# Graph-attention kernel: threshold that selects the general path, and the split of step units between the Scalar and Vector engines

A Trainium2 kernel in raw Bass, reviewed for correctness before it was run.

## The reference

~~~python
import numpy as np
import jax
import jax.numpy as jnp
def _softmax(x, axis=-1):
    return jax.nn.softmax(x, axis=axis)
def _gelu(x):
    return jax.nn.gelu(x, approximate=True)
def _silu(x):
    return jax.nn.silu(x)
def _sigmoid(x):
    return jax.nn.sigmoid(x)
def _layernorm(x, axis=-1, eps=1e-05):
    m = jnp.mean(x, axis=axis, keepdims=True)
    v = jnp.var(x, axis=axis, keepdims=True)
    return (x - m) / jnp.sqrt(v + eps)
def _scatter_add(tgt, idx, src, axis=0):
    return tgt.at[idx].add(src)
def _segment_sum(src, seg, n):
    return jax.ops.segment_sum(src, seg, n)
kernel_name = 'mk_adj_preln_d1_adj_r2_c8da03'
def setup_inputs(seed: int=0):
    np.random.seed(seed)
    _w = jnp.asarray
    def _rec_inputs():
        import jax
        import jax.numpy as jnp
        _gk = jax.random.key(seed)
        x = -0.006082 + 1.001 * jax.random.normal(jax.random.fold_in(_gk, 1), (8192, 64), jnp.float32)
        _a = jax.random.bernoulli(jax.random.fold_in(_gk, 2), 0.000488281, (8192, 8192))
        adj = _a.astype(jnp.int32)
        return (x, adj)
    x, adj = _rec_inputs()
    def _L0_gnn_setup():
        import jax, jax.numpy as jnp
        import numpy as np
        ALPHA = 0.2
        NEG_INF = -9000000000000000.0
        key = jax.random.key(seed)
        k1, k2, k3, k4 = jax.random.split(key, 4)
        N, F_IN, F_OUT = (512, 64, 64)
        h = jax.random.normal(k1, (N, F_IN), dtype=jnp.float32)
        adj = jax.random.randint(k2, (N, N), 0, 2, dtype=jnp.int32)
        lim_W = 1.414 * np.sqrt(6.0 / (F_IN + F_OUT))
        W = jax.random.uniform(k3, (F_IN, F_OUT), minval=-lim_W, maxval=lim_W, dtype=jnp.float32)
        lim_a = 1.414 * np.sqrt(6.0 / (2 * F_OUT + 1))
        a = jax.random.uniform(k4, (2 * F_OUT, 1), minval=-lim_a, maxval=lim_a, dtype=jnp.float32)
        return {'h': h, 'adj': adj, 'W': W, 'a': a}
    _L0_gnn_all = _L0_gnn_setup()
    _L0_gnn_in = {k: v for k, v in _L0_gnn_all.items() if k in ('W', 'a')}
    del _L0_gnn_all
    return {'x': x, 'adj': adj, 'L0_gnn_W': _L0_gnn_in['W'], 'L0_gnn_a': _L0_gnn_in['a']}
def reference(x, adj, L0_gnn_W, L0_gnn_a):
    import jax
    import jax.numpy as jnp
    def _L0_gnn_ref(h, adj, W, a):
        import jax, jax.numpy as jnp
        import numpy as np
        ALPHA = 0.2
        NEG_INF = -9000000000000000.0
        F_OUT = W.shape[1]
        Wh = h @ W
        a1, a2 = (a[:F_OUT, 0], a[F_OUT:, 0])
        e = (Wh @ a1)[:, None] + (Wh @ a2)[None, :]
        e = jax.nn.leaky_relu(e, negative_slope=ALPHA)
        scores = jnp.where(adj > 0, e, jnp.float32(NEG_INF))
        attention = jax.nn.softmax(scores, axis=1)
        h_prime = attention @ Wh
        return jax.nn.elu(h_prime)
    h = jnp.maximum(_layernorm(x, axis=-1), 0.0)
    x = x + _L0_gnn_ref(h, adj, L0_gnn_W, L0_gnn_a)
    return x
_drawn_inputs = setup_inputs
def setup_inputs(seed=0):
    import zlib
    import numpy as np
    out = dict(_drawn_inputs(seed))
    spreads = {}
    factors = {}
    for name, (base, spread) in spreads.items():
        noise = np.random.default_rng([zlib.crc32(name.encode()), seed]).standard_normal(out[name].shape)
        drawn = base * np.exp(spread * noise) if base else spread * noise
        out[name] = jnp.asarray(drawn.astype(out[name].dtype))
    for name, factor in factors.items():
        out[name] = (out[name] * factor).astype(out[name].dtype)
    return out
~~~

## The kernel before

This version passed the check below.

Parts that the change does not touch are left out, as marked.

~~~python
from contextlib import ExitStack
import concourse.bass as bass
from concourse import mybir
ALU = mybir.AluOpType
ACT = mybir.ActivationFunctionType
AX = mybir.AxisListType
F32 = mybir.dt.float32
BF16 = mybir.dt.bfloat16
F16 = mybir.dt.float16
I32 = mybir.dt.int32
P = 128
ALPHA = 0.2
EPS = 1e-5
BIG = 2.0 ** 40
TOP = 2.0 ** 15
LEAST = 2.0 ** 60
SPLIT = 2.0 ** 11
MASKED = -4.5e16
def build_gat(nc, x, adj, W, a, out, s_nodes):
    N, F = x.shape
    FE = F + 1
    FX = F + 2
    FP = 2 * FE
    JB = N // P
    K = 8
    G = JB // K
    WI = P * K
    KE = K // 2
    WU = WI
    UC = 2
    CJ = UC * P
    RC = 4
    TB = 2
    RU = 4
    BU = RC * UC
    QG = JB // BU
    AS = (0, 2, 3, 5, 6)
    VS = [u for u in range(BU) if u not in AS]
    DN = (1, 5)
    NS = 3
    NA = (2 * K + NS - 1) // NS
    LEAD = RU - 1
    NR = 4
    RR = JB // NR
    PR = RR // 2
    HP = PR // 2
    assert JB % BU == 0 and JB % K == 0 and BU % RU == 0 and 2 * F == P and HP % 2 == 0 and TB + NA == 8
    ctx = ExitStack()
    with ctx:
        def sb(name, shape, dt=F32):
            return ctx.enter_context(nc.sbuf_tensor(name, shape, dt))
        def sem(name):
            return ctx.enter_context(nc.semaphore(name))
        adj_ring = sb("adj_ring", [P, RC, K, CJ], I32)
        san = sb("san", [P, RC, K, CJ], BF16)
        srow = sb("srow", [P, N])
        Wh = sb("Wh", [P, JB, FX])
        V = sb("V", [P, JB, 3 * FP], F16)
        rings = sb("rings", [P, 2 * RU + BU, WU], BF16)
        mask = rings[:, 0:RU]
        up = rings[:, RU:2 * RU]
        step = rings[:, 2 * RU:2 * RU + BU]
        flat = rings[:, :, :].rearrange("p r w -> p (r w)").bitcast(F32)
        xh = flat[:, 0:JB * F].rearrange("p (r f) -> p r f", f=F)
        sq = san[:, :, :, :].rearrange("p s k j -> p (s k j)").bitcast(F32).rearrange("p (r f) -> p r f", f=F)
        hT = V[:, :, :].rearrange("p j v -> p (j v)")[:, 0:2 * (JB // 2) * P].bitcast(F32)
        ident = sb("ident", [P, P])
        identb = sb("identb", [P, P], BF16)
        ones = sb("ones", [P, P])
        zerob = sb("zerob", [P, NS * FP], BF16)
        W2 = sb("W2", [P, F])
        WT = sb("WT", [F, P])
        WT2 = sb("WT2", [F, F])
# ... lines 74 to 79 left out
        ext2 = sb("ext2", [3, 1])
        extd = sb("extd", [3, 3])
        lim = sb("lim", [P, 8])
        uu = sb("uu", [P, 4, JB])
        nt = sb("nt", [P, JB])
# ... lines 85 to 88 left out
        flag = sb("flag", [P, 1], I32)
        pool_mem = sb("pool_mem", [P, 4 * BU * FE])
        Y = pool_mem[:, :].rearrange("p (b h r f) -> p b h r f", b=2, h=2, f=FE)
        tree = pool_mem[:, 0:JB // 2 * F].rearrange("p (j f) -> p j f", f=F)
        acc_sb = pool_mem[:, 0:2 * K * FP]
        wh_sum = sb("wh_sum", [P, F])
        sT = sb("sT", [JB, P])
        tot = sb("tot", [P, FE])
        xg = sb("xg", [P, KE, F])
        parts = sb("parts", [P, KE, 2, FE])
        sums = sb("sums", [P, KE, FE])
        fixd = sb("fixd", [P, KE, FE])
        lone = sb("lone", [P, KE])
        rden = sb("rden", [P, KE])
        hp = sb("hp", [P, KE, F])
        neg = sb("neg", [P, KE, F])
        res = sb("res", [P, KE, F])
        psum = ctx.enter_context(nc.psum_tensor("psum", [P, 8, 512], F32))
        adjT = [psum[:, s, :].bitcast(BF16) for s in range(TB)]
        sum_bank = [psum[:, TB + b, :] for b in range(NA)]
        total_ps = sum_bank[NA - 1][:, FP:FP + F]
        spare = adj_ring[:, :, :, :].rearrange("p s k j -> p (s k j)").bitcast(F32)
        hT_ps = [psum[:, 0:2, :], psum[:, 2:4, :]]
        Wh_ps = [psum[:, 4:6, :], psum[:, 6:8, :]]
        half = [psum[:, 0:4, :], psum[:, 4:8, :]]
        s_x = [sem(f"x_loaded_{b}") for b in range(NR)]
        s_w = sem("weights_loaded")
# ... lines 116 to 137 left out
        s_ext = sem("extrema_step")
        s_extp = sem("extrema_product")
        s_lim = sem("limits_ready")
        s_norm = sem("norms_of_W_step")
# ... lines 142 to 177 left out
        ONE = 1
        STEPS = 9
# ... lines 180 to 182 left out
        TSTEPS = 11
        cuts = [2 * K * FE, K * FE, K * FE, K * F, K * F, K * F, K * F]
        at = [sum(cuts[:i]) for i in range(len(cuts) + 1)]
        lparts = spare[:, at[0]:at[1]].rearrange("p (k f) -> p k f", f=FE)
        lsum, lfix = [spare[:, at[i]:at[i + 1]].rearrange("p (k f) -> p k f", f=FE) for i in (1, 2)]
        lx, lhp, lneg, lres = [spare[:, at[i]:at[i + 1]].rearrange("p (k f) -> p k f", f=F) for i in (3, 4, 5, 6)]
        llone, lrden = spare[:, at[7]:at[7] + K], spare[:, at[7] + K:at[7] + 2 * K]
        def pair(c):
            return hT[:, c * P:(c + 1) * P]
        with nc.Block() as block:
            @block.sync
            def _(sp):
# ... lines 195 to 221 left out
                sp.wait_ge(s_xl, 32)
            @block.gpsimd
            def _(pool):
                pool.sem_inc(s_fix, ONE)
                nc.gpsimd.memset(ident[:, :], 0.0).then_inc(s_id0, 1)
                nc.gpsimd.memset(identb[:, :], 0.0).then_inc(s_id0, 1)
                nc.gpsimd.memset(ones[:, :], 1.0).then_inc(s_const, 1)
                nc.gpsimd.memset(zerob[:, :], 0.0).then_inc(s_const, 1)
                nc.gpsimd.memset(Wx[:, :], 0.0).then_inc(s_const, 1)
                nc.gpsimd.memset(eps[:, :], EPS).then_inc(s_const, 1)
                nc.gpsimd.memset(tot[:, F:FE], float(N)).then_inc(s_const, 1)
                nc.gpsimd.memset(ext[:, 2:3], 0.0).then_inc(s_const, 1)
                pool.wait_ge(s_id0, 2)
                for m in (ident, identb):
                    nc.gpsimd.affine_select(out=m[:, :], in_=m[:, :], compare_op=ALU.not_equal, fill=1.0, base=0,
                                            pattern=[[-1, P]], channel_multiplier=1).then_inc(s_const, 1)
                pool.wait_ge(s_const, 8)
                pool.wait_ge(s_w, 48)
                nc.gpsimd.tensor_copy(Wx[0:F, 0:F], W2[0:F, :]).then_inc(s_Wcopy, 1)
                nc.gpsimd.tensor_copy(Wx[F:P, FX:FX + F], W2[F:P, :]).then_inc(s_Wcopy, 1)
                pool.wait_ge(s_us, 1)
                for r in range(QG):
                    b = slice(r * BU, (r + 1) * BU)
                    for h in range(2):
                        if r == 0 and h == 0:
                            continue
                        if r >= 2:
                            pool.wait_ge(s_lo[h], r - 1)
                        nc.gpsimd.tensor_tensor(Y[:, r % 2, h, :, 0:F], Wh[:, b, 0:F],
                                                uu[:, 2 + h, b].unsqueeze(2).to_broadcast([P, BU, F]), ALU.mult)
                        nc.gpsimd.tensor_copy(Y[:, r % 2, h, :, F], uu[:, 2 + h, b]).then_inc(s_Y[h], 1)
                for h in range(2):
                    pool.wait_ge(s_lo[h], QG)
                nc.gpsimd.tensor_tensor(tree[:, :, :], Wh[:, 0:JB // 2, 0:F], Wh[:, JB // 2:JB, 0:F],
                                        ALU.add).then_inc(s_tree, 1)
                w, n = JB // 4, 1
                while w >= 1:
                    pool.wait_ge(s_tree, n)
                    nc.gpsimd.tensor_tensor(tree[:, 0:w, :] if w > 1 else wh_sum[:, :].unsqueeze(1), tree[:, 0:w, :],
                                            tree[:, w:2 * w, :], ALU.add).then_inc(s_tree, 1)
                    w, n = w // 2, n + 1
                pool.wait_ge(s_ab, 1)
                nc.gpsimd.tensor_scalar(ab[:, :, :, 1], ab[:, :, :, 0], 1.0 / SPLIT, None, ALU.mult).then_inc(s_ab4, 1)
                pool.wait_ge(s_ab4, 1)
                for c in range(2 * (G - 1)):
                    def after(k):
                        pool.wait_ge(s_fix, ONE + c * STEPS + k)
                    pool.dma_start(xg[:, :, :], x_v[c]).then_inc(s_xg, 16)
                    for v in s_evac:
                        pool.wait_ge(v, ONE + c // 2 + 1)
                    mine = acc_sb[:, c % 2 * KE * 2 * FP:(c % 2 + 1) * KE * 2 * FP]
                    acc_v = mine.rearrange("p (k f) -> p k f", f=FE)
                    nc.gpsimd.tensor_tensor(acc_v, acc_v, ab[:, c * KE:(c + 1) * KE].rearrange("p k s h -> p (k s h)")
                                            .unsqueeze(2).to_broadcast([P, 4 * KE, FE]), ALU.mult).then_inc(s_fix, 1)
                    after(1)
                    acc_h = mine.rearrange("p (k h f) -> p k h f", h=2, f=FE)
                    nc.gpsimd.tensor_tensor(parts[:, :, :, :].rearrange("p k s f -> p (k s) f"), acc_h[:, :, 0],
                                            acc_h[:, :, 1], ALU.add).then_inc(s_fix, 1)
                    after(2)
                    nc.gpsimd.tensor_tensor(sums[:, :, :], parts[:, :, 0], parts[:, :, 1], ALU.add).then_inc(s_fix, 1)
                    after(3)
                    nc.gpsimd.tensor_scalar(lone[:, :], sums[:, :, F], 0.0, None, ALU.is_equal).then_inc(s_fix, 1)
                    after(4)
                    nc.gpsimd.tensor_tensor(fixd[:, :, :], lone[:, :].unsqueeze(2).to_broadcast([P, KE, FE]),
                                            tot[:, :].unsqueeze(1).to_broadcast([P, KE, FE]), ALU.mult).then_inc(s_fix, 1)
                    after(5)
                    nc.gpsimd.tensor_tensor(fixd[:, :, :], fixd[:, :, :], sums[:, :, :], ALU.add).then_inc(s_fix, 1)
                    pool.wait_ge(s_rden, c + 1)
                    nc.gpsimd.tensor_tensor(hp[:, :, :], fixd[:, :, 0:F], rden[:, :].unsqueeze(2).to_broadcast([P, KE, F]),
                                            ALU.mult).then_inc(s_fix, 1)
                    after(7)
                    nc.gpsimd.tensor_scalar(neg[:, :, :], hp[:, :, :], 0.0, None, ALU.min).then_inc(s_neg, 1)
                    nc.gpsimd.tensor_scalar(hp[:, :, :], hp[:, :, :], 0.0, -1.0, ALU.max, ALU.add).then_inc(s_fix, 1)
                    after(8)
                    pool.wait_ge(s_xg, 16 * c + 16)
                    nc.gpsimd.tensor_tensor(hp[:, :, :], hp[:, :, :], xg[:, :, :], ALU.add).then_inc(s_fix, 1)
                    after(STEPS)
                    pool.wait_ge(s_exp, c + 1)
                    if c:
                        pool.wait_ge(s_out, 16 * c)
                    nc.gpsimd.tensor_tensor(res[:, :, :], hp[:, :, :], neg[:, :, :], ALU.add).then_inc(s_res, 1)
                    pool.wait_ge(s_res, c + 1)
                    pool.dma_start(out_v[c], res[:, :, :]).then_inc(s_out, 16)
                pool.wait_ge(s_out, 16 * 2 * (G - 1))
            @block.scalar
            def _(act):
                for v in s_san:
                    act.sem_inc(v, ONE)
                for v in s_evac[:NA // 2]:
                    act.sem_inc(v, ONE)
                for h in range(2):
                    act.dma_start(W2[h * F:(h + 1) * F, :], W).then_inc(s_w, 16)
                with nc.allow_non_contiguous_dma(reason="128 numbers"):
                    act.dma_start(a_sb[:, :], a.rearrange("(c f) o -> f (c o)", c=2)).then_inc(s_w, 16)
                def squares(b):
                    r = slice(b * RR, (b + 1) * RR)
                    act.wait_ge(s_xc, b + 1)
                    nc.scalar.activation(sq[:, r], xh[:, r], ACT.Square).then_inc(s_sq, 1)
                def copy_hT(b):
                    act.wait_ge(s_hT, b + 1)
                    nc.scalar.activation(hT[:, b * PR * P:(b + 1) * PR * P].rearrange("p (b w) -> p b w", b=2),
                                         hT_ps[b % 2], ACT.Relu).then_inc(s_hTc, 1)
                def deviation(b):
                    r = slice(b * RR, (b + 1) * RR)
                    act.wait_ge(s_var, b + 1)
                    nc.scalar.activation(stat[:, 3, r], stat[:, 2, r], ACT.Sqrt, bias=eps[:, :],
                                         scale=1.0 / F).then_inc(s_std, 1)
                act.wait_ge(s_wp, 1)
                nc.scalar.activation(WT[:, :], psum[0:F, 7, 0:P], ACT.Copy).then_inc(s_wt, 1)
                squares(0)
                act.wait_ge(s_wp, 2)
                act.wait_ge(s_Wcopy, 2)
                nc.scalar.activation(Wx[0:F, F:FX], psum[0:F, 7, P:P + 2], ACT.Copy).then_inc(s_wx, 1)
                nc.scalar.activation(Wx[F:P, FX + F:2 * FX], psum[F:P, 7, P:P + 2], ACT.Copy).then_inc(s_wx, 1)
                copy_hT(0)
                act.wait_ge(s_const, 8)
# ... lines 338 to 344 left out
                act.wait_ge(s_sTp, 1)
                nc.scalar.activation(sT[:, :], psum[0:JB, 1, 0:P], ACT.Copy).then_inc(s_sT, 1)
                act.wait_ge(s_lim, 1)
                t_all = Wh[:, :, F + 1]
                nc.scalar.activation(uu[:, 0], t_all, ACT.Exp, bias=lim[:, 3:4]).then_inc(s_u, 1)
                nc.scalar.activation(uu[:, 1], t_all, ACT.Exp, bias=lim[:, 4:5], scale=ALPHA).then_inc(s_u, 1)
                nc.scalar.activation(bt[:, :], t_all, ACT.Copy, scale=BIG).then_inc(s_small, 1)
                def high_parts(r):
                    b = slice(r * BU, (r + 1) * BU)
                    for h in range(2):
                        if r == 0 and h == 0:
                            act.wait_ge(s_Y0, 1)
                        else:
                            act.wait_ge(s_Y[h], r + h)
                        nc.scalar.activation(V[:, b, 2 * h * FP:2 * h * FP + FE], Y[:, r % 2, h], ACT.Copy,
                                             scale=1.0 / SPLIT).then_inc(s_hi[h], 1)
                high_parts(0)
                act.wait_ge(s_yy, 2)
                nc.scalar.activation(ab[:, :, :, 0], yy[:, :, :], ACT.Exp).then_inc(s_ab, 1)
                nc.scalar.activation(umin[:, :], lim[:, 1:2], ACT.Exp, bias=lim[:, 3:4], scale=-1.0)\
                    .then_inc(s_umin, 1)
                def prepare(m, g, q, parts_of=None):
                    for s in range(RC):
                        mine = [u for u in range(UC * s, UC * (s + 1)) if u in AS]
                        if mine:
                            act.wait_ge(s_up, m * BU + mine[-1] + 1)
# ... lines 371 to 378 left out
                def copy_sums(g):
                    act.wait_ge(s_group, g + 1)
                    act.wait_ge(s_fix, ONE + g * 2 * STEPS)
                    for b in range(NA // 2):
                        nc.scalar.activation(acc_sb[:, b * NS * FP:(b + 1) * NS * FP], sum_bank[b][:, 0:NS * FP],
# ... lines 384 to 409 left out
            def _(dve):
# ... lines 411 to 414 left out
                def centre(b):
# ... lines 416 to 418 left out
                    dve.wait_ge(s_sum, b + 1)
                    nc.vector.tensor_scalar(stat[:, 1, r], stat[:, 0, r], -1.0 / F, None, ALU.mult).then_inc(s_nm, 1)
                    dve.wait_ge(s_nm, b + 1)
                    nc.vector.tensor_tensor(xh[:, r], xh[:, r], stat[:, 1, r].unsqueeze(2).to_broadcast([P, RR, F]),
                                            ALU.add).then_inc(s_xc, 1)
                def variance(b):
# ... lines 425 to 427 left out
                def copy_Wh(b):
# ... lines 429 to 432 left out
                    for i in range(2):
                        r = slice(b * RR + i * 2 * HP, b * RR + (i + 1) * 2 * HP)
                        dve.wait_ge(s_Wh, 2 * b + i + 1)
                        nc.vector.tensor_tensor(Wh[:, r, :].rearrange("p (b j) f -> p b j f", b=2),
                                                Wh_ps[i][:, :, 0:HP * FX].rearrange("p b (j f) -> p b j f", f=FX),
                                                stat[:, 4, r].rearrange("p (b j) -> p b j", b=2).unsqueeze(3)
                                                .to_broadcast([P, 2, HP, FX]), ALU.mult).then_inc(s_Whc, 1)
                centre(0)
                centre(1)
                variance(0)
                centre(2)
                variance(1)
                copy_Wh(0)
                centre(3)
                variance(2)
                copy_Wh(1)
                variance(3)
                dve.wait_ge(s_wt, 1)
                nc.vector.tensor_tensor(WT2[:, :], WT[:, 0:F], WT[:, 0:F], ALU.mult).then_inc(s_norm, 1)
                dve.wait_ge(s_norm, 1)
                nc.vector.reduce_sum(norm2[:, :], WT2[:, :], axis=AX.X).then_inc(s_norm, 1)
                copy_Wh(2)
                copy_Wh(3)
                dve.wait_ge(s_Whc, 2 * NR)
                t_all = Wh[:, :, F + 1]
                nc.vector.tensor_reduce(ext[:, 0:1], t_all, AX.X, ALU.max).then_inc(s_ext, 1)
                nc.vector.tensor_reduce(ext[:, 1:2], t_all, AX.X, ALU.min).then_inc(s_ext, 1)
                dve.wait_ge(s_ext, 2)
                nc.vector.tensor_scalar(ext[:, 1:2], ext[:, 1:2], -1.0, None, ALU.mult).then_inc(s_ext, 1)
                dve.wait_ge(s_extp, 1)
                nc.vector.tensor_reduce(ext2[:, 0:1], psum[0:3, 0, 0:P], AX.X, ALU.max).then_inc(s_ext, 1)
                dve.wait_ge(s_ext, 4)
                nc.vector.tensor_scalar(extd[:, :], ident[0:3, 0:3], ext2[:, 0:1], None, ALU.mult).then_inc(s_ext, 1)
                dve.wait_ge(s_extp, 2)
                nc.vector.tensor_copy(lim[:, 0:3], psum[:, 0, P:P + 3]).then_inc(s_ext, 1)
                dve.wait_ge(s_ext, 6)
                nc.vector.tensor_scalar(lim[:, 3:4], lim[:, 0:1], -1.0, None, ALU.mult)
                nc.vector.tensor_scalar(lim[:, 4:5], lim[:, 0:1], -ALPHA, None, ALU.mult)
                nc.vector.tensor_scalar(lim[:, 5:6], lim[:, 2:3], 1.0, 1.0 / (TOP * SPLIT), ALU.max, ALU.mult).then_inc(s_lim, 1)
                dve.wait_ge(s_lim, 1)
                nc.vector.reciprocal(lim[:, 6:7], lim[:, 5:6]).then_inc(s_lim, 1)
                dve.wait_ge(s_u, 2)
                dve.wait_ge(s_lim, 2)
                nc.vector.tensor_scalar(uu[:, 2:4], uu[:, 0:2], lim[:, 6:7], None, ALU.mult).then_inc(s_us, 1)
                dve.wait_ge(s_us, 1)
                r = slice(0, BU)
                nc.vector.tensor_tensor(Y[:, 0, 0, :, 0:F], Wh[:, r, 0:F],
                                        uu[:, 2, r].unsqueeze(2).to_broadcast([P, BU, F]), ALU.mult)
                nc.vector.tensor_copy(Y[:, 0, 0, :, F], uu[:, 2, r]).then_inc(s_Y0, 1)
                def low_parts(r):
                    b = slice(r * BU, (r + 1) * BU)
                    for h in range(2):
                        o = 2 * h * FP
                        dve.wait_ge(s_hi[h], r + 1)
                        nc.vector.scalar_tensor_tensor(out=V[:, b, o + FE:o + FP], in0=V[:, b, o:o + FE],
                                                       scalar=-SPLIT, in1=Y[:, r % 2, h], op0=ALU.mult, op1=ALU.add)\
                            .then_inc(s_lo[h], 1)
                    dve.wait_ge(s_lo[1], r + 1)
                    nc.vector.tensor_scalar(V[:, b, FP:2 * FP], V[:, b, 2 * FP:3 * FP], -1.0, None,
                                            ALU.mult).then_inc(s_V, 1)
                s_all = Wh[:, :, F]
                nc.vector.tensor_scalar(yy[:, :, 0], s_all, lim[:, 0:1], 1 - ALPHA, ALU.add, ALU.mult).then_inc(s_yy, 1)
                dve.wait_ge(s_yy, 1)
                nc.vector.tensor_scalar(yy[:, :, 1], yy[:, :, 0], -1.0, 0.0, ALU.mult, ALU.min).then_inc(s_ext, 1)
                dve.wait_ge(s_ext, 7)
                nc.vector.tensor_scalar(yy[:, :, 0], yy[:, :, 0], 0.0, None, ALU.min).then_inc(s_yy, 1)
                nc.vector.tensor_scalar(nt[:, :], Wh[:, :, F + 1], -1.0, None, ALU.mult).then_inc(s_ext, 1)
                low_parts(0)
                dve.wait_ge(s_umin, 1)
                nc.vector.tensor_scalar(flag[:, :], umin[:, :], lim[:, 6:7], LEAST * SPLIT, ALU.mult, ALU.is_lt)\
                    .then_inc(s_flag, 1)
                dve.wait_ge(s_srow0, 16)
                dve.wait_ge(s_ext, 8)
                dve.wait_ge(s_hT, NR)
                def take_up(m, u):
                    dve.wait_ge(s_mask, TB + m * BU + u + 1)
                    if u in AS:
                        dve.wait_ge(s_stepA, m * len(AS) + AS.index(u) + 1)
                    else:
                        dve.wait_ge(s_stepV, m * len(VS) + VS.index(u) + 1)
# ... lines 513 to 529 left out
                def copy_sums(g):
                    dve.wait_ge(s_group, g + 1)
                    dve.wait_ge(s_fix, ONE + g * 2 * STEPS)
                    for b in range(NA // 2, NA):
                        w = min(NS * FP, 2 * K * FP - b * NS * FP)
                        nc.vector.tensor_copy(acc_sb[:, b * NS * FP:b * NS * FP + w], sum_bank[b][:, 0:w])\
                            .then_inc(s_evac[b], 1)
                    nc.vector.tensor_copy(tot[:, 0:F], total_ps).then_inc(s_evac[NA], 1)
                def masks(g, first, bodies):
                    with dve.Fori(first, first + bodies) as q:
# ... lines 540 to 542 left out
                def invert(c):
                    dve.wait_ge(s_fix, ONE + c * STEPS + 6)
                    nc.vector.reciprocal(rden[:, :], fixd[:, :, F]).then_inc(s_rden, 1)
                for q in range(QG):
                    for u in range(BU):
# ... lines 548 to 569 left out
                last = slice((G - 1) * K, G * K)
                acc_v = acc_sb.rearrange("p (k f) -> p k f", f=FE)
                nc.vector.tensor_tensor(acc_v, acc_v, ab[:, last].rearrange("p k s h -> p (k s h)").unsqueeze(2)
                                        .to_broadcast([P, 4 * K, FE]), ALU.mult).then_inc(s_tail, 1)
                after(1)
                acc_h = acc_sb.rearrange("p (k h f) -> p k h f", h=2, f=FE)
                nc.vector.tensor_tensor(lparts, acc_h[:, :, 0], acc_h[:, :, 1], ALU.add).then_inc(s_tail, 1)
                after(2)
# ... lines 578 to 581 left out
                after(4)
                nc.vector.tensor_tensor(lfix, llone.unsqueeze(2).to_broadcast([P, K, FE]),
                                        tot[:, :].unsqueeze(1).to_broadcast([P, K, FE]), ALU.mult).then_inc(s_tail, 1)
                after(5)
                nc.vector.tensor_tensor(lfix, lfix, lsum, ALU.add).then_inc(s_tail, 1)
                after(6)
                nc.vector.reciprocal(lrden, lfix[:, :, F]).then_inc(s_tail, 1)
                after(7)
                nc.vector.tensor_tensor(lhp, lfix[:, :, 0:F], lrden.unsqueeze(2).to_broadcast([P, K, F]),
                                        ALU.mult).then_inc(s_tail, 1)
                after(8)
                nc.vector.tensor_scalar(lneg, lhp, 0.0, None, ALU.min).then_inc(s_tail, 1)
                nc.vector.scalar_tensor_tensor(out=lhp, in0=lhp, scalar=0.0, in1=lx, op0=ALU.max,
                                               op1=ALU.add).then_inc(s_tail, 1)
                after(10)
                dve.wait_ge(s_lneg, 1)
                nc.vector.scalar_tensor_tensor(out=lres, in0=lneg, scalar=-1.0, in1=lhp, op0=ALU.add,
                                               op1=ALU.add).then_inc(s_tail, 1)
            @block.tensor
            def _(pe):
                for v in s_T + s_P:
                    pe.sem_inc(v, ONE)
                pe.wait_ge(s_w, 48)
                pe.wait_ge(s_const, 8)
                nc.tensor.transpose(psum[0:F, 7, 0:P], W2[:, :], ident[:, :]).then_inc(s_wp, 1)
                pe.wait_ge(s_wt, 1)
                nc.tensor.matmul(psum[:, 7, P:P + 2], WT[:, :], a_sb[:, :], start=True, stop=True).then_inc(s_wp, 1)
                def transpose_round(b):
                    pe.wait_ge(s_xc, b + 1)
                    if b >= 2:
                        pe.wait_ge(s_hTc, b - 1)
                    for c in range(PR):
                        r = 2 * (b * PR + c)
                        last = nc.tensor.transpose(hT_ps[b % 2][:, c // 4, (c % 4) * P:(c % 4 + 1) * P],
                                                   xh[:, r:r + 2, :].rearrange("p r f -> p (r f)"), ident[:, :])
                    last.then_inc(s_hT, 1)
                def Wh_half_rounds(b):
                    pe.wait_ge(s_hTc, b + 1)
                    for i in range(2):
                        if b:
                            pe.wait_ge(s_Whc, 2 * b + i - 1)
                        for c in range(HP):
                            last = nc.tensor.matmul(Wh_ps[i][:, c // (HP // 2), (c % (HP // 2)) * 2 * FX:
                                                             (c % (HP // 2) + 1) * 2 * FX],
                                                    pair(b * PR + i * HP + c), Wx[:, :], start=True, stop=True)
                        last.then_inc(s_Wh, 1)
                transpose_round(0)
                pe.wait_ge(s_wx, 2)
                for b in range(NR):
                    if b + 1 < NR:
                        transpose_round(b + 1)
                    Wh_half_rounds(b)
                pe.wait_ge(s_Whc, 2 * NR)
                nc.tensor.transpose(psum[0:JB, 1, 0:P], Wh[:, :, F], ident[:, :]).then_inc(s_sTp, 1)
                pe.wait_ge(s_ext, 3)
                pe.wait_ge(s_sq2, 1)
                nc.tensor.transpose(psum[0:3, 0, 0:P], ext[:, :], ident[:, :]).then_inc(s_extp, 1)
                pe.wait_ge(s_ext, 5)
                nc.tensor.matmul(psum[:, 0, P:P + 3], ones[0:3, :], extd[:, :], start=True, stop=True).then_inc(s_extp, 1)
                def transpose_unit(m, u):
                    if u % UC == 0:
                        pe.wait_ge(s_san[u // UC], ONE + m + 1)
                    pe.wait_ge(s_mask, m * BU + u + 1)
                    for k in range(K):
                        c = u % UC
                        last = nc.tensor.transpose(adjT[u % TB][:, k * P:(k + 1) * P],
                                                   san[:, u // UC, k, c * P:(c + 1) * P], identb[:, :])
                    last.then_inc(s_T[u], 1)
                def add_to_sums(i, n, edges, values):
                    done = 0
                    while done < n:
                        b, c = (i + done) // NS, (i + done) % NS
                        w = min(n - done, NS - c)
                        inst = nc.tensor.matmul(sum_bank[b][:, c * FP:(c + w) * FP], edges,
                                                values[:, done * FP:(done + w) * FP], start=False, stop=False,
                                                skip_group_check=True)
                        done += w
                    return inst
                def multiply_unit(m, u, q):
                    if u == 0:
                        pe.wait_ge(s_V, q + 1)
                    if u in DN:
                        pe.wait_ge(s_down, m * len(DN) + DN.index(u) + 1)
                    else:
                        pe.wait_ge(s_up, BU + m * BU + u + 1)
                    v = V[:, bass.ds(q * BU + u, 1), :].rearrange("p o v -> p (o v)")
                    for k in range(K):
                        mask_k = mask[:, u % RU, k * P:(k + 1) * P]
                        up_k = up[:, u % RU, k * P:(k + 1) * P]
                        add_to_sums(2 * k + 1, 1, mask_k, v[:, 2 * FP:3 * FP])
                        last = add_to_sums(2 * k, 1 if u in DN else 2, up_k, v[:, 0:2 * FP])
                    last.then_inc(s_P[u % RU], 1)
                def body(m, q, last=False):
                    for u in range(BU):
                        if u + LEAD < BU:
# ... lines 677 to 680 left out
                def open_group(g):
                    for b in range(NA):
                        pe.wait_ge(s_evac[b], ONE + g)
                        if b == NA - 1:
                            pe.wait_ge(s_evac[NA], ONE + g)
                        nc.tensor.matmul(sum_bank[b][:, 0:NS * FP], identb[:, :], zerob[:, :], start=True, stop=False,
                                         skip_group_check=True)
                def close_group():
                    pe.wait_ge(s_tree, 6)
                    nc.tensor.matmul(total_ps, ones[:, :], wh_sum[:, :], start=False, stop=True,
                                     skip_group_check=True).then_inc(s_group, 1)
                pe.wait_ge(s_lim, 1)
                pe.wait_ge(s_sT, 1)
                for u in range(LEAD):
# ... lines 695 to 701 left out
                with pe.Fori(0, QG - 1) as q:
                    body((G - 1) * QG + q, q)
                body(G * QG - 1, QG - 1, last=True)
                close_group()
        A = adj_ring[:, :, :, :].rearrange("p s k j -> p (s k j)")
        score = flat
        trow = srow
        whole = V[:, :, :].rearrange("p j v -> p (j v)").bitcast(F32)
        Wh1 = whole[:, 0:JB * FE].rearrange("p (j f) -> p j f", f=FE)
        probT = whole[:, JB * FE:JB * FE + N]
        xt, hpt, negt, rest = xg[:, 0], hp[:, 0], neg[:, 0], res[:, 0]
        rdent, rowmax = rden[:, 0:1], lone[:, 0:1]
        acc1 = psum[:, 0, 0:FE]
        Q = N // NR
        DSTEPS = 9
# ... lines 717 to 735 left out
        with nc.Block() as general:
# ... lines 737 to 765 left out
            def _(dve):
                with dve.If(needed(dve)):
# ... lines 768 to 772 left out
                    nc.vector.tensor_copy(Wh1[:, :, 0:F], Wh[:, :, 0:F]).then_inc(g_even, 1)
                    nc.vector.memset(Wh1[:, :, F:FE], 1.0).then_inc(g_even, 1)
                    dve.wait_ge(g_even, 2)
                    dve.wait_ge(g_odd, 2)
                    with dve.Fori(0, JB) as i:
# ... lines 778 to 781 left out
                        dve.wait_ge(g_read, ONE + i + 1)
                        nc.vector.tensor_scalar(score, score, -1.0, -MASKED, ALU.add, ALU.mult).then_inc(g_dve, 1)
                        after(1)
                        nc.vector.tensor_tensor(score, score, trow[:, :], ALU.add).then_inc(g_dve, 1)
# ... lines 786 to 789 left out
                        nc.vector.scalar_tensor_tensor(out=score, in0=score, scalar=ALPHA, in1=score, op0=ALU.mult,
                                                       op1=ALU.max).then_inc(g_dve, 1)
                        after(4)
                        nc.vector.tensor_reduce(rowmax, score, AX.X, ALU.max).then_inc(g_dve, 1)
                        after(5)
                        nc.vector.tensor_scalar(rowmax, rowmax, -1.0, None, ALU.mult).then_inc(g_dve, 1)
                        for r in (0, 2):
                            dve.wait_ge(g_round, NR + i * NR + r + 1)
                            nc.vector.tensor_copy(*probT_round(r)).then_inc(g_even, 1)
                        dve.wait_ge(g_acc, i + 1)
                        nc.vector.reciprocal(rdent, acc1[:, F:FE]).then_inc(g_dve, 1)
                        after(7)
                        nc.vector.tensor_scalar(hpt, acc1[:, 0:F], rdent, None, ALU.mult).then_inc(g_dve, 1)
                        after(8)
                        nc.vector.tensor_scalar(negt, hpt, 0.0, None, ALU.min).then_inc(g_dve, 1)
                        dve.wait_ge(g_neg, i + 1)
                        nc.vector.tensor_scalar(hpt, hpt, 0.0, -1.0, ALU.max, ALU.add).then_inc(g_fin, 1)
                        dve.wait_ge(g_fin, 2 * i + 1)
                        nc.vector.tensor_tensor(hpt, hpt, negt, ALU.add).then_inc(g_fin, 1)
# ... lines 809 to 842 left out
_INS = ["x", "adj", "L0_gnn_W", "L0_gnn_a"]
def kernel(**inputs):
# ... lines 845 to 849 left out
    for name in _INS:
        v = np.ascontiguousarray(inputs[name])
        arrays[f"in_{name}"] = v
        args.append(nc.dram_tensor(f"in_{name}", v.shape, mybir.dt.from_np(v.dtype), kind="ExternalInput").ap())
    y = nc.dram_tensor("out_y", arrays["in_x"].shape, F32, kind="ExternalOutput").ap()
    s_nodes = nc.dram_tensor("s_nodes", [arrays["in_x"].shape[0]], F32, kind="Internal").ap()
# ... lines 856 to 859 left out
~~~

## The change

The kernel computes attention with factored exponentials, using fp16 high and low parts of `u` and `u*Wh`. It falls back to a general path only when the smallest factor would leave the fp16 normal range, so `LEAST` becomes 2^-14, the smallest normal fp16 value. The step matrices of each eight-unit body are redistributed: the Scalar engine makes units 0, 2, 4, 6 and 7, and the Vector engine makes 1, 3 and 5. The remaining edits only wrap long lines.

~~~diff
--- before.py
+++ after.py
@@ -12,9 +12,9 @@
 ALPHA = 0.2
 EPS = 1e-5
 BIG = 2.0 ** 40
 TOP = 2.0 ** 15
-LEAST = 2.0 ** 60
+LEAST = 2.0 ** -14
 SPLIT = 2.0 ** 11
 MASKED = -4.5e16
 def build_gat(nc, x, adj, W, a, out, s_nodes):
     N, F = x.shape
@@ -33,9 +33,9 @@
     TB = 2
     RU = 4
     BU = RC * UC
     QG = JB // BU
-    AS = (0, 2, 3, 5, 6)
+    AS = (0, 2, 4, 6, 7)
     VS = [u for u in range(BU) if u not in AS]
     DN = (1, 5)
     NS = 3
     NA = (2 * K + NS - 1) // NS
@@ -282,14 +282,15 @@
                     after(3)
                     nc.gpsimd.tensor_scalar(lone[:, :], sums[:, :, F], 0.0, None, ALU.is_equal).then_inc(s_fix, 1)
                     after(4)
                     nc.gpsimd.tensor_tensor(fixd[:, :, :], lone[:, :].unsqueeze(2).to_broadcast([P, KE, FE]),
-                                            tot[:, :].unsqueeze(1).to_broadcast([P, KE, FE]), ALU.mult).then_inc(s_fix, 1)
+                                            tot[:, :].unsqueeze(1).to_broadcast([P, KE, FE]), ALU.mult)\
+                        .then_inc(s_fix, 1)
                     after(5)
                     nc.gpsimd.tensor_tensor(fixd[:, :, :], fixd[:, :, :], sums[:, :, :], ALU.add).then_inc(s_fix, 1)
                     pool.wait_ge(s_rden, c + 1)
-                    nc.gpsimd.tensor_tensor(hp[:, :, :], fixd[:, :, 0:F], rden[:, :].unsqueeze(2).to_broadcast([P, KE, F]),
-                                            ALU.mult).then_inc(s_fix, 1)
+                    nc.gpsimd.tensor_tensor(hp[:, :, :], fixd[:, :, 0:F],
+                                            rden[:, :].unsqueeze(2).to_broadcast([P, KE, F]), ALU.mult).then_inc(s_fix, 1)
                     after(7)
                     nc.gpsimd.tensor_scalar(neg[:, :, :], hp[:, :, :], 0.0, None, ALU.min).then_inc(s_neg, 1)
                     nc.gpsimd.tensor_scalar(hp[:, :, :], hp[:, :, :], 0.0, -1.0, ALU.max, ALU.add).then_inc(s_fix, 1)
                     after(8)
@@ -467,9 +468,10 @@
                 nc.vector.tensor_copy(lim[:, 0:3], psum[:, 0, P:P + 3]).then_inc(s_ext, 1)
                 dve.wait_ge(s_ext, 6)
                 nc.vector.tensor_scalar(lim[:, 3:4], lim[:, 0:1], -1.0, None, ALU.mult)
                 nc.vector.tensor_scalar(lim[:, 4:5], lim[:, 0:1], -ALPHA, None, ALU.mult)
-                nc.vector.tensor_scalar(lim[:, 5:6], lim[:, 2:3], 1.0, 1.0 / (TOP * SPLIT), ALU.max, ALU.mult).then_inc(s_lim, 1)
+                nc.vector.tensor_scalar(lim[:, 5:6], lim[:, 2:3], 1.0, 1.0 / (TOP * SPLIT), ALU.max,
+                                        ALU.mult).then_inc(s_lim, 1)
                 dve.wait_ge(s_lim, 1)
                 nc.vector.reciprocal(lim[:, 6:7], lim[:, 5:6]).then_inc(s_lim, 1)
                 dve.wait_ge(s_u, 2)
                 dve.wait_ge(s_lim, 2)
@@ -636,9 +638,10 @@
                 pe.wait_ge(s_ext, 3)
                 pe.wait_ge(s_sq2, 1)
                 nc.tensor.transpose(psum[0:3, 0, 0:P], ext[:, :], ident[:, :]).then_inc(s_extp, 1)
                 pe.wait_ge(s_ext, 5)
-                nc.tensor.matmul(psum[:, 0, P:P + 3], ones[0:3, :], extd[:, :], start=True, stop=True).then_inc(s_extp, 1)
+                nc.tensor.matmul(psum[:, 0, P:P + 3], ones[0:3, :], extd[:, :], start=True, stop=True)\
+                    .then_inc(s_extp, 1)
                 def transpose_unit(m, u):
                     if u % UC == 0:
                         pe.wait_ge(s_san[u // UC], ONE + m + 1)
                     pe.wait_ge(s_mask, m * BU + u + 1)
~~~

## The check

The check is the build for the chip, then a run in the instruction-level simulator with its race detector on. The run must end, and the outputs must be finite and agree with the reference within bounds. The ways it can end:

A. it passes
B. a data race: two accesses to the same memory (SBUF, PSUM or DRAM) that nothing orders, a PSUM bank conflict among them
C. a semaphore race: a wait that different increments can meet, or an increment or clear that is not ordered with a wait and can change what the wait sees
D. deadlock or hang: instructions wait on each other for ever, whether the build finds the cycle, the simulator stops, or the run times out
E. NaN or inf turns up in an output or on the way
F. wrong values: finite, but they differ from the reference by more than the check allows
G. a read of memory that was never written or still holds another tile's data, or an access out of bounds
H. the build refuses the kernel: no space, an operand or instruction that the hardware rules do not allow, or a check of the builder such as low-precision accumulation
I. the chip stops the program with an error

## The review, before the run

**What the threshold does.** `flag` is `umin * lim[6] < LEAST * SPLIT`.
- `lim[6]` is at most TOP*SPLIT = 2^26 and `umin` is at most 1. The old right side was 2^71, so the old flag was always true and the general block always ran.
- The right side is now 2^-3. For these inputs `t` should have a standard deviation near 1.2, so its spread over 8192 nodes is about 9 and `umin` is about 2^-13.
- With a bound on |Wh| of order 10, `lim[6]` is about 2^22. The product is near 2^9, far above 2^-3, so the flag becomes 0.
- The fast path's values now reach the check. Earlier the general path presumably wrote over them, so they need their own proof.

**Fast-path algebra.**
- `uu` holds exp(t-tmax) and exp(ALPHA(t-tmax)). `yy` gives min(0, ±(1-ALPHA)(s+tmax)). Together these are the two leaky-ReLU branches normalised by the larger one.
- Column 2k receives `up`·V0. Column 2k+1 receives `mask`·V1 plus `up`·(-V1), because `V[:, b, FP:2*FP]` is the negated third part. A `DN` unit adds only one column of `up`, which fits `mask` having been replaced by mask minus up.
- The high part is Y/SPLIT and the low part is Y - SPLIT*high. `ab[..., 1]` is `ab[..., 0]`/SPLIT, so the two recombine correctly.
- |V| is at most 2^15, inside fp16. The smallest high part of `u` is about 2^-2, a normal number.
- Rows without neighbours have exactly zero sums. `lone` then selects `tot`, with N in column F, which is the reference's uniform softmax.
- `s_fix` gets nine increments per `c`, matching STEPS. `s_tree` gets 1+5 = 6, matching `pe.wait_ge(s_tree, 6)`.

**Accumulation.** `open_group` starts each bank with one zero matmul over NS*FP = 390 columns. Every later matmul uses `start=False`. This is the one-opening-matmul-per-bank rule in the Trainium skill's "PSUM — Partial Sum Buffer". `total_ps` at columns 130 to 193 lies inside the zeroed range.

**Step buffers.** `step[:, u]` is written by ScalarE or VectorE and read by `take_up`.
- For ScalarE units the write follows `act.wait_ge(s_up, m * BU + mine[-1] + 1)`. The last units per stage were 0, 3, 5, 6 and are now 0, 2, 4, 7. In stage 3, waiting for unit 7 also covers unit 6.
- `s_up` evidently starts at BU = 8, since PE waits for `BU + m * BU + u + 1`. The first trip's wait for 8 therefore passes.
- `s_stepA` counts five per body and `s_stepV` three. Waits use `len(AS)`, `len(VS)` and `.index(u)`, so they follow the new tuples.
- Every combination was exercised before: 1 was Vector with down, 5 Scalar with down, 4 and 7 Vector only. Now 1 and 5 are Vector with down, 3 is Vector only and the rest are Scalar only. No new kind of unit appears.
- `xh` takes 4096 floats, exactly the `mask` and `up` rings, so `step` does not alias it.

**Deadlock.** Only stage 3 waits longer, for up(m-1,7) instead of up(m-1,6).
- PE first needs san slot 3 of body m for transpose (m,6), issued at u=3 of body m. By then multiply(m-1,7) has been issued, and it already needed up(m-1,7).
- The transposes of (m+1,0..2) inside body m need only slots 0 and 1, whose waits are equal or shorter.
- At a group end, both `copy_sums` wait for `s_group`, which itself needs that last up.

**Least trust.** The least certain place is the first group's `high_parts`/`low_parts` exchange, whose placement is not shown. With VectorE running `low_parts(q+1)` between take_up 6 and take_up 7 of body q, a cycle needs ScalarE to run `high_parts(q+1)` behind the stage 3 wait of body q+1. PE needs V(q+1) only at the next body, so that placement is unlikely. The other doubt is a `g_*` wait left outside the general block's `If`; the visible engine wraps its work in `dve.If(needed(dve))`.

The line wraps change no operand or increment.

Chances: A 0.85, B 0.02, C 0.01, D 0.05, E 0.01, F 0.04, G 0.01, H 0.005, I 0.005.
Forecast: A

## The result

The version passed the check.

## Which parts matter

Each of these was run through the same check:

- the change without its part at lines 286 to 286 (from `tot[:, :].unsqueeze(1).to_broadcast([P, KE, FE]), ALU.mult).then_inc(s`) of the kernel before: passed the check
- the change without its part at lines 290 to 291 (from `nc.gpsimd.tensor_tensor(hp[:, :, :], fixd[:, :, 0:F], rden[:, :].unsqu`) of the kernel before: passed the check
- the change without its part at lines 640 to 640 (from `nc.tensor.matmul(psum[:, 0, P:P + 3], ones[0:3, :], extd[:, :], start=`) of the kernel before: passed the check

## Why

Two edits change what the machine does: `LEAST` and `AS`. The rest wraps lines. Three of the four wraps were left out in separate runs and each run passed. The fourth wrap, on the `lim[:, 5:6]` line, keeps its operands and its single `.then_inc(s_lim, 1)`. No run isolates `LEAST` or `AS`, so the code has to carry those two.

**Threshold.** `lim[5]` is at least 1/(TOP*SPLIT), so its reciprocal `lim[6]` is at most 2^26. `umin` is the exponential of smallest t minus largest t, so it is at most 1. The old right side, `LEAST * SPLIT`, was 2^71, and `ALU.is_lt` always gave 1. The new right side is 2^-14 * 2^11 = 2^-3.

The high part stored in `V` is Y/SPLIT. The test therefore asks whether the smallest high part of `u` is below 2^-14, the smallest normal fp16 number. From the reference's distributions, `umin` is estimated near 2^-13 and, with a norm bound of order 10, `lim[6]` near 2^22. The smallest high part is then about 2^-2, and the flag should be 0.

**Precision of the fast path.** If `lim[2]` bounds |Wh|, the largest high part is at most about 2^15, below fp16's maximum. Its rounding error, times SPLIT, is at most about 2^15, so the low part fits too. `ab[:, :, :, 1]` is `ab[:, :, :, 0]` times 1/SPLIT, which matches the low part's scale. If that factor had been left out, the low sums would have been 2^11 too large (not run). A much smaller `LEAST` would send inputs with a wide spread of t through fp16 subnormals; these inputs would not show it (not run).

**Step buffers.** ScalarE makes the steps of units in `AS`. Each stage first waits `act.wait_ge(s_up, m * BU + mine[-1] + 1)`.
- With the new tuple the last units of the four stages are 0, 2, 4 and 7, so body m waits for m*8 + 1, + 3, + 5 and + 8.
- PE waits `s_up` at `BU + m * BU + u + 1` for units outside `DN`. These counts carry an offset of one body, so the ScalarE wait concerns the previous body's use of the same buffer.
- Stage 3 now holds units 6 and 7, and the wait on 7 covers both. Waiting on `mine[0]` would have let unit 7 be rewritten before its last reader (not run).

**Counts.** `AS` still has five units and `VS` three. `take_up` waits `m * len(AS) + AS.index(u) + 1`, or the same form with `VS`, so the counts move with the tuples. `mine` is built in unit order, while `AS.index` uses tuple order. The two agree because the tuple is ascending. An unordered tuple would have waited on counts that belong to other units (not run).

**Progress.** ScalarE's stage 3 of body m waits for VectorE's take-up of unit 7 in body m-1. That take-up needs the step made in body m-1's stage 3, which is earlier still. The run ended, so this longer wait closes no cycle.

**Accumulators.** Six sum banks and two transpose banks fill the eight. Each sum bank is opened once per group with `start=True` over 390 columns and later matmuls use `start=False`. `total_ps`, at columns 130 to 193 of the last bank, lies inside the opened range. Neither edit touches this, but the checked output depends on it if the general path is skipped.

**Not settled.** The flag's value in the run is not shown, and the body of `needed` and some of the lines that compute the norm bound are left out. That the fast path produced the checked output is an inference. The bounds of the check are not shown either.

## On a chip

The fast path rests on ScalarE `ACT.Exp` for `uu`, `ab` and `umin`, and the Trainium skill's "ScalarE: Activation LUTs" reports `exp` errors of up to 165 ULP measured on trn2 for inputs in [1, 2), and up to 187 ULP computed from the tables over [-10, 10]. Whether the simulator evaluates the same tables is not shown, so the numerical margin on a chip stays open.

## The review in hindsight

The review forecast A and was right. Two steps decided it. It worked the threshold into numbers (2^71 before, 2^-3 after, about 2^9 on the left) and so saw that the fast path needed its own proof. It also recomputed the per-stage waits, "0, 3, 5, 6 and are now 0, 2, 4, 7", and saw that "In stage 3, waiting for unit 7 also covers unit 6."

One statement is firmer than its support: "the old flag was always true and the general block always ran." The first half follows from printed lines. The second depends on what `needed` tests, which is not printed. "The fast path's values now reach the check" inherits the same gap, and also rests on an estimated norm bound. Neither affects the forecast.

## What to carry to other kernels

When a constant in a guard changes, compute both sides with the real input ranges and find which path now produces the output; a path whose result was hidden before needs its own check of ranges and scales. When work is moved between engines by a list, recompute every wait that uses the list's last element, length or index, and check that the list's order matches the order of the increments. Here a new split with the same counts and an ascending list passed.
